# A change to a kernel

A Trainium2 kernel in raw Bass. Each change is traced through the code before it is run; then its result is given, and at the end why.

## The inputs

From the reference program:

~~~python
kernel_name = 'mk_gps_d1_gnn_r16_cd2c35'
~~~

The reference program's inputs, by name, type and shape:

~~~text
x: float32 [625, 1024]
src: int32 [20000]
dst: int32 [20000]
L0_gnn_W_self0: float32 [1024, 1024]
L0_gnn_W_neigh0: float32 [1024, 1024]
L0_gnn_b0: float32 [1024]
L0_gnn_W_self1: float32 [1024, 1024]
L0_gnn_W_neigh1: float32 [1024, 1024]
L0_gnn_b1: float32 [1024]
L0_mix_Wq: float32 [1024, 1024]
L0_mix_Wk: float32 [1024, 1024]
L0_mix_Wv: float32 [1024, 1024]
L0_mix_Wo: float32 [1024, 1024]
L0_mix_bo: float32 [1024]
L0_ffn_router_w: float32 [1024, 8]
L0_ffn_w1: float32 [8, 1024, 1024]
L0_ffn_w2: float32 [8, 1024, 1024]
L0_ffn_shared_gate_up: float32 [1024, 2048]
L0_ffn_shared_down: float32 [1024, 1024]
L0_ffn_shared_gate_w: float32 [1024, 1]
~~~

## The kernel

This version passes the check below. Parts that the changes do not touch are left out, as marked.

~~~python
import concourse.bass as bass
from concourse import mybir
from contextlib import ExitStack
def gps_layer(nc, x, src, dst, w_self0, w_neigh0, b0, w_self1, w_neigh1, b1,
              wq, wk, wv, wo, bo, router_w, w1, w2, gate_up, down, gate_w, out):
    f32, f32r, f16 = mybir.dt.float32, mybir.dt.float32r, mybir.dt.float16
    i32, u32 = mybir.dt.int32, mybir.dt.uint32
    ALU, ACT, AX = mybir.AluOpType, mybir.ActivationFunctionType, mybir.AxisListType
    N, D = x.shape
    E = src.shape[0]
    T = 125
    NT = N // T
    KF = D // 128
    HW = D // 2
    HK = KF // 2
    TP = 628
    TH = TP // 2
    LASTH = N - TH
    DH = 64
    HH = HW // DH
    X = router_w.shape[1]
    XP = X + 2
    B = 256
    BC = B // 128
    MAXB = X + (2 * N - X) // B + 1
    SLOTC = MAXB * BC
    CP = 125
    NC = E // CP
    NG = 5
    CG = NC // NG
    CB = 4
    GB = CG // CB
    OHB = 2
    GP = GB // OHB
    CD = (3, 2, 2, 2)
    DIGIT = 4096.0
    EPS = 1e-5
    assert CG * CP < DIGIT and CG % (CB * OHB) == 0 and NT * T == N and NC * CP == E
    halves = lambda m: [m[:, h * HW:(h + 1) * HW].rearrange("(k p) n -> p k n", p=128) for h in range(2)]
    gate, up = gate_up[:, 0:D], gate_up[:, D:2 * D]
    V, K, Q, O = halves(wv), halves(wk), halves(wq), halves(wo)
    N0, S0, N1, S1 = halves(w_neigh0), halves(w_self0), halves(w_neigh1), halves(w_self1)
    G, U, Dn = halves(gate), halves(up), halves(down)
    STREAM = [V[0], V[1], K[0], K[1], Q[0], Q[1], O[0], O[1], N0[0], S0[0], N0[1], S0[1],
              N1[0], S1[0], N1[1], S1[1], G[0], U[0], G[1], U[1], Dn[0]]
    (J_V, J_K, J_Q, J_O, J_L0, J_L1, J_GU, J_D, J_X) = (0, 2, 4, 6, 8, 12, 16, 20, 21)
    w1v = w1.rearrange("e (k p) n -> p e k n", p=128)
    w2v = w2.rearrange("e (k p) n -> p e k n", p=128)
    RING = 4
    units = [("deg",)]
    KLAG = QLAG = 2
    Q_SPLITS = {0: (5, 0), 1: (5, 1), NT + 1: (6, 0), NT + 3: (6, 1)}
    for m in range(KF + KLAG):
        units += ([("k", m)] if m < KF else []) + ([("ctx", 0)] if m == KF + KLAG - 1 else [])
        units += [("kt", m - KLAG)] if m >= KLAG else []
    units += [("ctx", 1)]
    for m in range(2 * NT + QLAG):
        if m < 2 * NT:
            units += [("q", m)]
        if m >= QLAG:
            units += [("qt", m - QLAG)]
        if m == 2 * NT - 1:
            units += [("at", n) for n in range(HK)]
    units += [("at", n) for n in range(HK, KF)]
    units += [("o", h, i) for h in range(2) for i in range(NT)]
    for h in range(2):
        units += [("g0", h, i) for i in range(NT)] + [("h", h * HK + n) for n in range(HK)]
    for h in range(2):
        units += [("g1", h, i) for i in range(NT)]
        for i in range(NT):
            units += [("x1", h, i)] + ([("x2t", i - 1)] if h and i else [])
    GEARLY = 2
    units += [("gt", 0), ("lg",), ("gt", 1), ("x2t", NT - 1), ("lt",)]
    for h in range(2):
        units += [("gt", h * HK + n) for n in range(HK) if h or n >= GEARLY] + ([("pos",)] if h == 0 else [])
        units += [("up", h * HK + n) for n in range(HK)]
    units += [("xe", s, f) for s in range(BC) for f in range(2)]
    units += [("sd", 0, i) for i in range(NT)]
    U0 = len(units)
    place = {key: n for n, key in enumerate(units)}
    ROWS = [(s, f) for s in range(BC) for f in range(2)]
    FIRST, LATER = ROWS[:2], ROWS[2:]
    block_units = ([("he", n) for n in range(KF // 2)] + [("xe+", s, f) for s, f in FIRST]
                   + [("y", 0, 0)] + [("xe+", s, f) for s, f in LATER]
                   + [("y", h, s) for h in range(2) for s in range(BC)][1:])
    BU = len(block_units) // RING
    assert BU * RING == len(block_units)
    place.update({key: U0 + n for n, key in enumerate(block_units)})
    place.update({("sd", 1, i): U0 + i for i in range(NT)})
    SIDE = 3
    side = []
    for g in range(NG):
        side += ([("v", 0, g - 1)] if g else []) + [("xt", g, 0), ("xt", g, 1)] + ([("v", 1, g - 1)] if g else [])
    side += [("v", 0, NT - 1), ("v", 1, NT - 1)]
    side_place = {key: n for n, key in enumerate(side)}
    assert NG == NT
    slot = lambda key: RING + side_place[key] % SIDE if key in side_place else place[key] % RING
    use = lambda key: side_place[key] // SIDE if key in side_place else place[key] // RING
    last_unit = {J_V: ("v", 0, NT - 1), J_V + 1: ("v", 1, NT - 1), J_GU: ("gt", HK - 1), J_GU + 1: ("up", HK - 1),
                 J_GU + 2: ("gt", KF - 1), J_GU + 3: ("up", KF - 1), J_D: ("sd", 0, NT - 1)}
    for h in range(2):
        last_unit.update({J_K + h: ("k", (h + 1) * HK - 1), J_Q + h: ("q", (h + 1) * NT - 1), J_O + h: ("o", h, NT - 1),
                          J_L0 + 2 * h: ("g0", h, NT - 1), J_L0 + 2 * h + 1: ("h", (h + 1) * HK - 1),
                          J_L1 + 2 * h: ("g1", h, NT - 1), J_L1 + 2 * h + 1: ("x1", h, NT - 1),
                          J_X + h: ("he", (h + 1) * HK // 2 - 1), J_X + 2 + h: ("y", h, BC - 1)})
    assert J_D == J_X - 1 and place[last_unit[J_D]] == U0 - 1
    v_d = nc.dram_tensor("values", (N, D), f32, kind="Internal").ap()
    attn_d = nc.dram_tensor("attn_out", (N, D), f32, kind="Internal").ap()
    xn2_d = nc.dram_tensor("xn2_rows", (N, D), f32, kind="Internal").ap()
    slot_d = nc.dram_tensor("token_of_slot", (SLOTC * 128, 1), u32, kind="Internal").ap()
    y_d = nc.dram_tensor("expert_rows", (SLOTC * 128, D), f32, kind="Internal").ap()
    y_c = y_d.rearrange("(c p) f -> p c f", p=128)
    y_block = lambda c, f0, f1: y_c[:, bass.ds(c, 1), f0:f1].rearrange("p c f -> p (c f)")
    tok = lambda a: a.rearrange("(i p) f -> p i f", p=T)
    tile = lambda i: slice(i * T, (i + 1) * T)
    ctx = ExitStack()
    with ctx:
        sem = lambda name: ctx.enter_context(nc.semaphore(name))
        BASE = (nc.sbuf_base + 31) // 32 * 32
        def at(name, offset, shape, dt):
            return nc.alloc_sbuf_tensor_at(name, shape, dt, offset=BASE + offset)
        HALF = KF * HW * 4
# ... lines 123 to 127 left out
        PAIR = 2 * KF * TP * 4
        RC = R2 + PAIR
        CS = (NT * TP * 4 + 31) // 32 * 32
        VS = (NT * TH * 4 + 31) // 32 * 32
        RCS = 2 * CS
        RG = RC + RCS
        RGS = NT * D * 4
        o_misc = RG + RGS
        w_hi = [at(f"w_hi{b}", o_w + 2 * b * HALF, [128, KF, HW], f32r) for b in range(2)]
        w_lo = [at(f"w_lo{b}", o_w + (2 * b + 1) * HALF, [128, KF, HW], f32r) for b in range(2)]
        w_raw = [at(f"w_raw{b}", o_raw + b * HALF // 2, [128, HK, HW], f32) for b in range(2)]
        xt_hi = at("xt_hi", R1, [128, KF, TP], f32r)
        xt_lo = at("xt_lo", R1 + PAIR // 2, [128, KF, TP], f32r)
# ... lines 141 to 145 left out
        TAIL = R2 + RGS
# ... lines 147 to 157 left out
        XE = KF * B * 4
# ... lines 159 to 180 left out
        def following(name, shape, dt, size):
            t = at(name, off[0], shape, dt)
            off[0] += (shape[1] * (shape[2] if len(shape) > 2 else 1) * size + 31) // 32 * 32
            return t
# ... lines 185 to 243 left out
        ps = [ctx.enter_context(nc.psum_tensor(f"ps{n}", [128, 2, 512], f32)) for n in range(RING)]
        PS = lambda key: ps[slot(key)]
        side_banks = [ps[2][:, 1, :], ps[3][:, 0, :], ps[3][:, 1, :]]
        PB = lambda key: side_banks[slot(key) - RING] if slot(key) >= RING else ps[slot(key)][:, 0, :]
        as32 = lambda ap: ap.bitcast(f32)
        moving = lambda key: PS(key)[:, :, 0:TH]
        def halved(t, k, p=128):
            return t[0:p, k, :].rearrange("p (c n) -> p c n", c=2)
        ready = [sem(f"psum_ready{n}") for n in range(RING + SIDE)]
        free = [sem(f"psum_free{n}") for n in range(RING + SIDE)]
        w_loaded = [sem(f"w_loaded{n}") for n in range(2)]
        hi_done = sem("hi_done")
        lo_done = sem("lo_done")
# ... lines 257 to 295 left out
        results += [("x2t", i, f) for i in range(NT) for f in range(2)]
        results += [("up", n) for n in range(KF)] + [("xe", s, f) for s in range(BC) for f in range(2)]
        nth = {key: n + 1 for n, key in enumerate(results)}
        R0 = len(results)
        block_results = [("he", n) for n in range(KF // 2)] + [("xe+", s, f) for s in range(BC) for f in range(2)]
        nth.update({key: R0 + n + 1 for n, key in enumerate(block_results)})
        BR = len(block_results)
        block = ctx.enter_context(nc.Block())
        @block.sync
        def _(sp):
            sp.dma_start(src_i[:, :], src.rearrange("(p c) -> p c", c=NC)).then_inc(idx_loaded, 16)
            sp.dma_start(dst_i[:, :], dst.rearrange("(p c) -> p c", c=NC)).then_inc(idx_loaded, 16)
            sp.dma_start(x_s[:, :, :], tok(x)).then_inc(x_loaded, 16)
            sp.dma_start(b0_s[:, :], b0.rearrange("(k p) -> p k", p=128),
                         allow_slow_non_contiguous=True).then_inc(b0_loaded, 16)
            def load(job, view):
                for s in range(2):
                    if job > 0:
                        sp.wait_ge(lo_done, 2 * (job - 1) + s + 1)
                    sp.dma_start(w_raw[s][:, :, :], view[:, s * HK:(s + 1) * HK, :]).then_inc(w_loaded[s], 16)
            for job in range(J_X):
                if job == J_O + 1:
                    sp.wait_ge(ready[slot(("at", KF - 1))], use(("at", KF - 1)) + 1)
                    sp.dma_start(bias_o[:, 0, :], bo.partition_broadcast(T)).then_inc(bias_loaded, 16)
                    sp.dma_start(bias_o[:, 1, :], b1.partition_broadcast(T)).then_inc(bias_loaded, 16)
                if job == J_L1 + 2:
                    sp.wait_ge(ready[slot(("h", KF - 1))], use(("h", KF - 1)) + 1)
                    sp.wait_ge(o_stored[0], 16 * NT)
                    sp.wait_ge(o_stored[1], 16 * NT)
                    sp.dma_start(x1[:, :, :], tok(x)).then_inc(x1_loaded, 16)
                    sp.dma_start(part[:, :, :], tok(attn_d)).then_inc(x1_loaded, 16)
                    sp.dma_start(rw_raw[:, :, 0:X], router_w.rearrange("(k p) e -> p k e", p=128)).then_inc(rw_loaded, 16)
                    sp.dma_start(rw_raw[:, :, X:X + 1], gate_w.rearrange("(k p) e -> p k e", p=128),
                                 allow_slow_non_contiguous=True).then_inc(rw_loaded, 16)
                if job == J_GU + 1:
                    sp.wait_ge(ln_done, 2 * NT)
                    sp.dma_start(tok(xn2_d), part[:, :, :]).then_inc(xn2_stored, 16)
                if job == J_Q:
                    sp.wait_ge(cnt_ready, NG)
                    for n in range(2):
                        sp.wait_ge(v_stored[n], 16 * NT)
                    sp.dma_start(v_tok[:, :, :], tok(v_d)).then_inc(v_loaded, 16)
                load(job, STREAM[job])
            sp.wait_ge(table_ready, 1)
            blocks = sp.value_load(table[0:1, 1, 0:1], min_val=1, max_val=MAXB - 1)
            with sp.Fori(0, blocks) as j:
                expert = sp.value_load(table[0:1, 0, bass.ds(j, 1)], min_val=0, max_val=X - 1)
                for i in range(4):
                    for s in range(2):
                        sp.wait_ge(lo_done, j * 8 + (2 * (J_X + i - 1) + s + 1))
                        view = (w1v if i < 2 else w2v)[:, bass.ds(expert, 1), s * HK:(s + 1) * HK,
                                                       (i % 2) * HW:(i % 2 + 1) * HW]
                        sp.dma_start(w_raw[s][:, :, :], view.rearrange("p e k n -> p (e k) n")).then_inc(w_loaded[s], 16)
            for s in range(2):
                sp.wait_ge(lo_done, blocks * 8 + (2 * (J_X - 1) + s + 1))
                sp.dma_start(w_raw[s][:, :, :], Dn[1][:, s * HK:(s + 1) * HK, :]).then_inc(w_loaded[s], 16)
            for i in range(NT):
                for h in range(2):
                    sp.wait_ge(out_ready, 2 * i + h + 1)
                    cols_h = slice(h * HW, (h + 1) * HW)
                    sp.dma_start(out[i * T:(i + 1) * T, cols_h], x1[:, i, cols_h]).then_inc(out_stored, 16)
            sp.wait_ge(out_stored, 16 * 2 * NT)
        @block.gpsimd
        def _(pool):
            nc.gpsimd.iota(iota_n[:, :], [[1, N + 1]], base=0, channel_multiplier=0,
# ... lines 361 to 412 left out
            pool.wait_ge(table_ready, 1)
            blocks = pool.value_load(table[0:1, 1, 0:1], min_val=1, max_val=MAXB - 1)
            nc.gpsimd.tensor_copy(idx2[:, :], cols[:, 0:BC]).then_inc(idx_ready, 1)
            pool.wait_ge(idx_ready, 1)
            for s in range(BC):
                nc.gpsimd.indirect_dma_start(
                    out=xg[:, s, :], out_offset=None, in_=xn2_d,
                    in_offset=bass.IndirectOffsetOnAxis(ap=idx2[:, s:s + 1], axis=0)).then_inc(xg_loaded, 16)
            pool.wait_ge(ready[slot(("up", KF - 1))], use(("up", KF - 1)) + 1)
            pool.wait_ge(prod_done, KF)
            nc.gpsimd.memset(zrow[:, :], 0.0)
            nc.gpsimd.drain().then_inc(zrow_set, 1)
            with pool.Fori(0, blocks) as j:
# ... lines 426 to 428 left out
                for s in range(BC):
                    nc.gpsimd.indirect_dma_start(
                        out=xg[:, s, :], out_offset=None, in_=xn2_d,
                        in_offset=bass.IndirectOffsetOnAxis(ap=idx2[:, s:s + 1], axis=0)).then_inc(xg_loaded, 16)
            pool.wait_ge(xg_loaded, blocks * (16 * BC) + 16 * BC)
            pool.wait_ge(lo_out, blocks * BR + R0)
            for s in range(BC):
                pool.wait_ge(y_stored[s], blocks * 32 + 16)
            pool.sem_inc(gather_clear, 1)
            pool.wait_ge(gather_clear, 1)
# ... lines 439 to 445 left out
        def _(act):
            copy = nc.scalar.copy
            def wait_unit(key, base=None):
                act.wait_ge(ready[slot(key)], use(key) + 1 if base is None else base * BU + (use(key) + 1))
            def split_hi(job, base=None, quarters=(0, 1)):
                b = job % 2
                shift = (lambda v, per: v) if base is None else (lambda v, per: base * per + v)
                if job >= 2:
                    wait_unit(last_unit[job - 2], base)
                for s in quarters:
                    act.wait_ge(w_loaded[s], shift(16 * (job + 1), 64))
                    copy(w_hi[b][:, s * HK:(s + 1) * HK, :], w_raw[s][:, :, :]).then_inc(hi_done, 1)
            def destinations(g, p):
                for b in range(OHB):
                    n = g * GB + p * OHB + b
                    act.wait_ge(oh_free, n + 1)
                    for c in range(CD[p], CB):
                        nc.scalar.activation(away[:, c - CD[p], :], iota_n[:, 0:TH], ACT.Abs,
                                             bias=edge[:, n * CB + c, 1:2], scale=-1.0)
                    nc.scalar.drain()
                    for c in range(CD[p], CB):
                        nc.scalar.activation(dst_oh[:, b * CB + c, :], away[:, c - CD[p], :], ACT.Relu,
                                             bias=edge[:, n * CB + c, 2:3], scale=edge[:, n * CB + c, 3:4])
                    nc.scalar.drain().then_inc(oha_ready, 1)
            act.wait_ge(iotas_set, 1)
            act.wait_ge(edges_set, 1)
            def hi_of(key, out_ap, in_ap, base=None):
                wait_unit(key, base)
                copy(out_ap, in_ap).then_inc(hi_out, 1)
            def normal_hi(i):
                for f in range(2):
                    hi_of(("xt", i, f), xt_hi[:, f * HK:(f + 1) * HK, i * T:(i + 1) * T],
                          PB(("xt", i, f))[:, 0:HK * T].rearrange("p (k t) -> p k t", t=T))
            def values(h, i):
                key = ("v", h, i)
                n = [k for k in side if k[0] == "v"].index(key)
                wait_unit(key)
                if i:
                    act.wait_ge(v_stored[h], 16 * i)
                copy(v_s[:, h, :], PB(key)[0:T, :]).then_inc(v_copied, 1)
                act.wait_ge(v_copied, n + 1)
                nc.scalar.drain().then_inc(free[slot(key)], 1)
                act.dma_start(v_d[i * T:(i + 1) * T, h * HW:(h + 1) * HW], v_s[:, h, :]).then_inc(v_stored[h], 16)
# ... lines 489 to 524 left out
            def keys_back(m):
                key = ("kt", m)
                wait_unit(key)
                copy(k_tok[:, 0:4, m * 128:(m + 1) * 128],
                     PS(key)[0:T, 0, :].rearrange("p (i n) -> p i n", i=4)).then_inc(kt_done, 1)
                copy(k_tok[:, 4, m * 128:(m + 1) * 128], PS(key)[0:T, 1, 0:128]).then_inc(kt_done, 1)
                act.wait_ge(kt_done, 2 * (m + 1))
                nc.scalar.drain().then_inc(free[slot(key)], 1)
# ... lines 533 to 549 left out
            def attention_hi(n):
                hi_of(("at", n), halved(at_hi, n), moving(("at", n)))
# ... lines 552 to 578 left out
            for h in range(2):
                split_hi(J_L0 + 2 * h + 1)
                for i in range(NT):
                    hi_of(("g0", h, i), g_hi[:, i, :], PS(("g0", h, i))[0:T, 0, :])
                split_hi(J_L0 + 2 * h + 2)
                for n in range(HK):
                    if h == 0 and n == 0:
                        act.wait_ge(o_stored[0], 16 * NT)
                        act.wait_ge(o_stored[1], 16 * NT)
                    act.wait_ge(h_relu, h * HK + n + 1)
                    hi_of(("h", h * HK + n), halved(t2_hi, h * HK + n), moving(("h", h * HK + n)))
            for h in range(2):
                split_hi(J_L1 + 2 * h + 1)
                for i in range(NT):
                    hi_of(("g1", h, i), g_hi[:, i, :], PS(("g1", h, i))[0:T, 0, :])
                split_hi(J_L1 + 2 * h + 2)
            act.wait_ge(rw_loaded, 32)
            copy(rw_hi[:, :, :], rw_raw[:, :, :]).then_inc(rwh_done, 1)
            def normal_hi_2(i):
                wait_unit(("x2t", i))
                for f in range(2):
                    copy(t2_hi[:, f * HK:(f + 1) * HK, i * T:(i + 1) * T],
                         PS(("x2t", i))[:, f, 0:HK * T].rearrange("p (k t) -> p k t", t=T)).then_inc(hi_out, 1)
# ... lines 602 to 614 left out
            def gate(n):
                key = ("gt", n)
                wait_unit(key)
                if n == 0:
                    act.wait_ge(xn2_stored, 16)
                if n >= HK:
                    act.wait_ge(prod_done, n - HK + 1)
                nc.scalar.activation(gate_s[:, n % HK, :].rearrange("p (c n) -> p c n", c=2), moving(key),
                                     ACT.Silu).then_inc(gate_done, 1)
                act.wait_ge(gate_done, n + 1)
                nc.scalar.drain().then_inc(free[slot(key)], 1)
# ... lines 626 to 629 left out
            for h in range(2):
                split_hi(J_GU + 2 * h + 1)
                for n in range(h * HK or 1, (h + 1) * HK):
                    gate(n)
                split_hi(J_GU + 2 * h + 2)
                for n in range(HK):
                    act.wait_ge(prod_done, h * HK + n + 1)
                    hi_of(("up", h * HK + n), halved(s_hi, h * HK + n), moving(("up", h * HK + n)))
            for s in range(BC):
                for f in range(2):
                    hi_of(("xe", s, f), xe_hi[:, f * HK:(f + 1) * HK, s * 128:(s + 1) * 128],
                          PS(("xe", s, f))[:, 0, :].rearrange("p (k t) -> p k t", t=128))
            split_hi(J_X)
            act.wait_ge(table_ready, 1)
            blocks = act.value_load(table[0:1, 1, 0:1], min_val=1, max_val=MAXB - 1)
            act.wait_ge(zrow_set, 1)
            for s in range(BC):
                act.dma_start(y_c[:, (MAXB - 1) * BC + s, 0:HW], zrow[:, 0:HW]).then_inc(y_stored[s], 16)
                act.dma_start(y_c[:, (MAXB - 1) * BC + s, HW:D], zrow[:, HW:D]).then_inc(y_rows, 16)
            with act.Fori(blocks, MAXB - 1) as j:
                for s in range(BC):
                    act.dma_start(y_block(j * BC + s, 0, D), zrow[:, :]).then_inc(y_rows, 16)
            with act.Fori(0, blocks) as j:
                for h in range(2):
                    split_hi(J_X + h + 1, j)
                    for n in range(h * HK // 2, (h + 1) * HK // 2):
                        key = ("he", n)
# ... lines 657 to 660 left out
                def rows_hi(s, f):
                    hi_of(("xe+", s, f), xe_hi[:, f * HK:(f + 1) * HK, s * 128:(s + 1) * 128],
                          PS(("xe+", s, f))[:, 0, :].rearrange("p (k t) -> p k t", t=128), j)
                for s, f in FIRST:
                    rows_hi(s, f)
                for h in range(2):
                    split_hi(J_X + 2 + h + 1, j)
                    for s in range(BC):
                        key = ("y", h, s)
                        wait_unit(key, j)
                        act.wait_ge(y_stored[s], j * 32 + (16 * h + 16))
                        copy(y_s[:, s, :], PS(key)[:, 0, :]).then_inc(y_copied, 1)
                        act.wait_ge(y_copied, j * (2 * BC) + (h * BC + s + 1))
                        act.sem_inc(free[slot(key)], 1)
                        act.dma_start(y_block(j * BC + s, h * HW, (h + 1) * HW), y_s[:, s, :]).then_inc(y_stored[s], 16)
                        if h == s == 0:
                            for rows in LATER:
                                rows_hi(*rows)
                act.sem_inc(y_rows, 16 * BC)
        @block.vector
        def _(dve):
            V_ = nc.vector
            def split_lo(job, base=None, quarters=(0, 1)):
                b = job % 2
                for s in quarters:
                    done = 2 * job + s + 1
                    dve.wait_ge(hi_done, done if base is None else base * 8 + done)
                    k = slice(s * HK, (s + 1) * HK)
                    V_.tensor_tensor(w_lo[b][:, k, :], w_raw[s][:, :, :], as32(w_hi[b][:, k, :]),
                                     ALU.subtract).then_inc(lo_done, 1)
            def lo_of(key, out_ap, in_ap, hi_ap, base=None):
                dve.wait_ge(hi_out, nth[key] if base is None else base * BR + nth[key])
                V_.tensor_tensor(out_ap, in_ap, as32(hi_ap), ALU.subtract).then_inc(lo_out, 1)
                dve.wait_ge(lo_out, nth[key] if base is None else base * BR + nth[key])
                dve.sem_inc(free[slot(key)], 1)
            def wait_unit(key, base=None):
                dve.wait_ge(ready[slot(key)], use(key) + 1 if base is None else base * BU + (use(key) + 1))
            def moments(in_ap):
                for c in range(2):
                    V_.bn_stats(st[:, c, :], in_ap[:, c * HW:(c + 1) * HW])
                V_.drain()
                V_.bn_aggr(mv[:, :], st[:, :, :])
                V_.drain()
                V_.tensor_scalar(ve[:, :], mv[:, 1:2], EPS, None, ALU.add).then_inc(ln_var, 1)
# ... lines 705 to 729 left out
            def one_hots(g, p):
                for b in range(OHB):
                    n = g * GB + p * OHB + b
                    dve.wait_ge(oh_free, n + 1)
                    for c in range(CB):
                        e = n * CB + c
                        V_.tensor_scalar(src_oh[:, b * CB + c, :], iota_n[:, :], edge[:, e, 0:1], None, ALU.is_equal)
                        if c < CD[p]:
                            V_.tensor_scalar(dst_oh[:, b * CB + c, :], iota_n[:, 0:TH], edge[:, e, 1:2], edge[:, e, 2:3],
                                             ALU.is_equal, ALU.mult)
                    V_.drain().then_inc(oh_ready, 1)
            def unpack():
                V_.tensor_scalar(ch[:, :, :], cv[:, :, :], 1.0 / DIGIT, -(DIGIT / 2 - 1) / DIGIT, ALU.mult, ALU.add)
                V_.drain()
                V_.scalar_tensor_tensor(cv[:, :, :], ch[:, :, :], -DIGIT, cv[:, :, :], ALU.mult, ALU.add)
                V_.tensor_tensor(c_f[:, :, 1, :], c_f[:, :, 1, :], ch[:, :, :], ALU.add)
                V_.drain()
                V_.tensor_tensor(c_f[:, :, 0, :], c_f[:, :, 0, :], cv[:, :, :], ALU.add)
                V_.drain().then_inc(cv_free, 1)
            dve.wait_ge(iotas_set, 1)
            def transposed_lo(key, lo, hi, i, f, w=T, base=None):
                at_ = (slice(None), slice(f * HK, (f + 1) * HK), slice(i * w, (i + 1) * w))
                lo_of(key, lo[at_], PB(key)[:, 0:HK * w].rearrange("p (k t) -> p k t", t=w), hi[at_], base)
# ... lines 753 to 820 left out
            def attention_lo(n):
                lo_of(("at", n), halved(at_lo, n), moving(("at", n)), halved(at_hi, n))
# ... lines 823 to 875 left out
            def normal_lo_2(i):
                for f in range(2):
                    at_ = (slice(None), slice(f * HK, (f + 1) * HK), tile(i))
                    dve.wait_ge(hi_out, nth[("x2t", i, f)])
                    V_.tensor_tensor(t2_lo[at_], PS(("x2t", i))[:, f, 0:HK * T].rearrange("p (k t) -> p k t", t=T),
                                     as32(t2_hi[at_]), ALU.subtract).then_inc(lo_out, 1)
                V_.drain().then_inc(free[slot(("x2t", i))], 1)
# ... lines 883 to 940 left out
            def shared_lo(h):
                for n in range(h * HK, (h + 1) * HK):
                    key = ("up", n)
                    wait_unit(key)
                    dve.wait_ge(gate_done, n + 1)
                    V_.tensor_tensor(moving(key), moving(key), gate_s[:, n % HK, :].rearrange("p (c n) -> p c n", c=2),
                                     ALU.mult).then_inc(prod_done, 1)
                    lo_of(key, halved(s_lo, n), moving(key), halved(s_hi, n))
            split_lo(J_GU + 1)
            wait_unit(("pos",))
            pos = PS(("pos",))[0:T, 0, 0:NT * X].rearrange("p (i e) -> p i e", e=X)
# ... lines 952 to 985 left out
            V_.drain().then_inc(table_ready, 1)
            for h in range(2):
                if h:
                    split_lo(J_GU + 2 * h + 1)
                split_lo(J_GU + 2 * h + 2)
                shared_lo(h)
            for s in range(BC):
                for f in range(2):
                    transposed_lo(("xe", s, f), xe_lo, xe_hi, s, f, 128)
            def shared_out(h, i, base=None):
                key = ("sd", h, i)
                wait_unit(key, base)
                part_h = x1[:, i, h * HW:(h + 1) * HW]
                V_.scalar_tensor_tensor(part_h, PS(key)[0:T, 0, :], wts[:, 2, i:i + 1], part_h, ALU.mult, ALU.add)
                V_.drain().then_inc(free[slot(key)], 1)
            split_lo(J_X)
            for i in range(NT):
                shared_out(0, i)
            blocks = dve.value_load(table[0:1, 1, 0:1], min_val=1, max_val=MAXB - 1)
            with dve.Fori(0, blocks) as j:
                for h in range(2):
                    split_lo(J_X + h + 1, j)
                    for n in range(h * HK // 2, (h + 1) * HK // 2):
                        key = ("he", n)
                        two = lambda t: t[:, 2 * n:2 * n + 2, :].rearrange("p k n -> p (k n)")
                        lo_of(key, two(he_lo), PS(key)[:, 0, :], two(he_hi), j)
                for s, f in FIRST:
                    transposed_lo(("xe+", s, f), xe_lo, xe_hi, s, f, 128, j)
                split_lo(J_X + 3, j)
                for s, f in LATER:
                    transposed_lo(("xe+", s, f), xe_lo, xe_hi, s, f, 128, j)
                split_lo(J_X + 4, j)
            for i in range(NT):
                for c in range(2):
                    dve.wait_ge(yg_loaded[i][c], 16)
                    V_.scalar_tensor_tensor(x1[:, i, :], y_g[c][:, i, :], wts[:, c, i:i + 1], x1[:, i, :],
                                            ALU.mult, ALU.add)
                    V_.drain()
                V_.drain().then_inc(out_ready, 1)
                shared_out(1, i, blocks)
                V_.drain().then_inc(out_ready, 1)
        @block.tensor
        def _(pe):
            mat = nc.tensor.matmul
            def claim(key, base=None):
                if base is not None:
                    pe.wait_ge(free[slot(key)], base * BU + use(key))
                elif use(key) > 0:
                    pe.wait_ge(free[slot(key)], use(key))
            def passes(out_ap, left, right, start, stop):
                (lh, ll), (rh, rl) = left, right
                mat(out_ap, lh, rh, start=start, stop=False)
                mat(out_ap, lh, rl, start=False, stop=False)
                return mat(out_ap, ll, rh, start=False, stop=stop)
            def weights(job, base=None):
                pe.wait_ge(lo_done, 2 * (job + 1) if base is None else base * 8 + 2 * (job + 1))
                return w_hi[job % 2], w_lo[job % 2]
            def by_tokens(key, out_ap, operand, job, tokens, start=True, stop=True, arrives=None):
                wh, wl = w_hi[job % 2], w_lo[job % 2]
                for k in range(KF):
                    if arrives and arrives(k) is not None:
                        pe.wait_ge(lo_out, arrives(k))
                    last = passes(out_ap, [t[:, k, tokens] for t in operand], (wh[:, k, :], wl[:, k, :]),
                                  start and k == 0, stop and k == KF - 1)
                return last
            def by_features(key, n, operand, job, stop=True, banks=(0, 1)):
                wh, wl = w_hi[job % 2], w_lo[job % 2]
                for c in banks:
                    for k in range(KF):
                        w_cols = slice(n % HK * 128, (n % HK + 1) * 128)
                        last = passes(PS(key)[:, c, 0:TH], (wh[:, k, w_cols], wl[:, k, w_cols]),
                                      [t[:, k, c * TH:(c + 1) * TH] for t in operand], k == 0, stop and k == KF - 1)
                return last
            XT, T2, AT, SH, HE = (xt_hi, xt_lo), (t2_hi, t2_lo), (at_hi, at_lo), (s_hi, s_lo), (he_hi, he_lo)
            pe.wait_ge(iotas_set, 1)
            acc = [ps[n // 2][0:T, n % 2, 0:TH] for n in range(NT)]
            def transposes(key, source, count, width, ins, base=None):
                claim(key, base)
                for a in range(count):
                    last = nc.tensor.transpose(PB(key)[:, a * width:(a + 1) * width], source(a), ident[0:ins, 0:ins])
                last.then_inc(ready[slot(key)], 1)
            def values(h, i):
                key = ("v", h, i)
                weights(J_V + h)
                pe.wait_ge(lo_out, nth[("xt", i, 1)])
                claim(key)
                by_tokens(key, PB(key)[0:T, :], XT, J_V + h, tile(i)).then_inc(ready[slot(key)], 1)
            def count(g, lo, hi):
                with pe.Fori(lo, hi) as c:
                    for b in range(OHB):
                        pe.wait_ge(oh_ready, c * OHB + (g * GB + b + 1))
                        pe.wait_ge(oha_ready, c * OHB + (g * GB + b + 1))
                        for e in range(b * CB, (b + 1) * CB):
                            for n in range(NT):
                                last = mat(acc[n], src_oh[:, e, n * T:(n + 1) * T], dst_oh[:, e, :], start=False, stop=False)
                        last.then_inc(oh_free, 1)
# ... lines 1082 to 1110 left out
            def context(c):
                pe.wait_ge(kt_done, 2 * (c + 1) * HK)
                if c == 0:
                    pe.wait_ge(v_loaded, 16)
                key = ("ctx", c)
                claim(key)
                for p in range(HK):
                    m = c * HK + p
                    for i in range(NT):
                        last = mat(PS(key)[:, 0, p * 128:(p + 1) * 128], k_tok[:, i, m * 128:(m + 1) * 128],
                                   v_tok[:, i, m * 128:(m + 1) * 128], start=i == 0, stop=i == NT - 1)
                last.then_inc(ready[slot(key)], 1)
            def keys_back(m):
                key = ("kt", m)
                pe.wait_ge(k_expd, m + 1)
                claim(key)
                for i in range(NT):
                    last = nc.tensor.transpose(PS(key)[0:T, i // 4, i % 4 * 128:(i % 4 + 1) * 128],
                                               k_exp[:, m % 2, tile(i)], ident[:, :])
                last.then_inc(ready[slot(key)], 1)
            for m in range(KF + KLAG):
                if m < KF:
# ... lines 1133 to 1135 left out
                    claim(key)
                    by_features(key, m, XT, J_K + m // HK).then_inc(ready[slot(key)], 1)
                if m == KF + KLAG - 1:
                    context(0)
# ... lines 1140 to 1142 left out
            def attend(n):
                key = ("at", n)
                pe.wait_ge(ctx_done, 2)
                pe.wait_ge(qt_done, NT if n < HK else 2 * NT)
                claim(key)
                for c in range(2):
                    last = mat(PS(key)[:, c, 0:TH], ctx_s[:, n, :], q_t[n // HK][:, n % HK, c * TH:(c + 1) * TH], start=True, stop=True)
                last.then_inc(ready[slot(key)], 1)
            for m in range(2 * NT + QLAG):
                if m < 2 * NT:
# ... lines 1153 to 1155 left out
                    claim(key)
                    by_tokens(key, PS(key)[0:T, 0, :], XT, J_Q + m // NT, tile(m % NT)).then_inc(ready[slot(key)], 1)
                if m >= QLAG:
                    n = m - QLAG
# ... lines 1160 to 1193 left out
            def normal_across(i):
                key = ("x2t", i)
                pe.wait_ge(ln_done, NT + i + 1)
                claim(key)
                for k in range(KF):
                    last = nc.tensor.transpose(PS(key)[:, k // HK, k % HK * T:(k % HK + 1) * T],
                                               part[:, i, k * 128:(k + 1) * 128], ident[0:T, 0:T])
                last.then_inc(ready[slot(key)], 1)
            for h in range(2):
# ... lines 1203 to 1210 left out
                for i in range(NT):
# ... lines 1212 to 1218 left out
                    last.then_inc(ready[slot(key)], 1)
                    if h and i:
                        normal_across(i - 1)
            assert TH <= (NT - 2) * T
            weights(J_GU)
            def gates(n, c):
                if c == 0:
                    claim(("gt", n))
                last = by_features(("gt", n), n, T2, J_GU, banks=(c,))
                if c == 1:
                    last.then_inc(ready[slot(("gt", n))], 1)
            def logits(c):
                for k in range(KF):
                    last = passes(PS(("lg",))[0:XP, c, 0:TH], (rw_hi[:, k, :], rw_lo[:, k, :]),
                                  [t[:, k, c * TH:(c + 1) * TH] for t in T2], k == 0, k == KF - 1)
                return last
# ... lines 1235 to 1252 left out
            for h in range(2):
                for a, name in enumerate(("gt", "up")):
                    job = J_GU + 2 * h + a
                    weights(job)
                    for n in range(GEARLY if job == J_GU else h * HK, (h + 1) * HK):
                        key = (name, n)
                        claim(key)
                        by_features(key, n, T2, job).then_inc(ready[slot(key)], 1)
                    if h == 0 and a == 0:
                        key = ("pos",)
                        pe.wait_ge(m_ready, 1)
# ... lines 1264 to 1268 left out
                            mat(out_ap, tri[:, 0:T], mm[:, i, :], start=i == 0, stop=True)
                        for i in range(NT):
                            last = mat(PS(key)[0:T, 1, 0:X], ones16[:, 0:T], mm[:, i, :], start=i == 0, stop=i == NT - 1)
                        last.then_inc(ready[slot(key)], 1)
            pe.wait_ge(xg_loaded, 16 * BC)
            for s in range(BC):
                for f in range(2):
                    transposes(("xe", s, f), lambda a: xg[:, s, (f * HK + a) * 128:(f * HK + a + 1) * 128], HK, 128, 128)
            pe.wait_ge(lo_out, nth[("up", KF - 1)])
            def shared_out(h, job, base=None):
                weights(job, base)
                for i in range(NT):
                    key = ("sd", h, i)
                    claim(key, base)
                    by_tokens(key, PS(key)[0:T, 0, :], SH, job, tile(i)).then_inc(ready[slot(key)], 1)
            shared_out(0, J_D)
            pe.wait_ge(table_ready, 1)
            blocks = pe.value_load(table[0:1, 1, 0:1], min_val=1, max_val=MAXB - 1)
            with pe.Fori(0, blocks) as j:
                pe.wait_ge(lo_out, j * BR + R0)
                for h in range(2):
                    wh, wl = weights(J_X + h, j)
                    for n in range(h * HK // 2, (h + 1) * HK // 2):
                        key = ("he", n)
                        claim(key, j)
# ... lines 1294 to 1300 left out
                def rows_across(s, f):
                    transposes(("xe+", s, f), lambda a: xg[:, s, (f * HK + a) * 128:(f * HK + a + 1) * 128],
                               HK, 128, 128, j)
                for s, f in FIRST:
                    rows_across(s, f)
                for h in range(2):
                    weights(J_X + 2 + h, j)
                    for s in range(BC):
                        key = ("y", h, s)
                        claim(key, j)
                        by_tokens(key, PS(key)[:, 0, :], HE, J_X + h, slice(s * 128, (s + 1) * 128),
                                  arrives=(lambda k: j * BR + nth[("he", k // 2)] if k % 2 == 0 and k >= KF // 2 else None)
                                  if h == s == 0 else None).then_inc(ready[slot(key)], 1)
                        if h == s == 0:
                            for rows in LATER:
                                rows_across(*rows)
            shared_out(1, J_X, blocks)
_INS = ['x', 'src', 'dst', 'L0_gnn_W_self0', 'L0_gnn_W_neigh0', 'L0_gnn_b0', 'L0_gnn_W_self1', 'L0_gnn_W_neigh1',
        'L0_gnn_b1', 'L0_mix_Wq', 'L0_mix_Wk', 'L0_mix_Wv', 'L0_mix_Wo', 'L0_mix_bo', 'L0_ffn_router_w', 'L0_ffn_w1',
        'L0_ffn_w2', 'L0_ffn_shared_gate_up', 'L0_ffn_shared_down', 'L0_ffn_shared_gate_w']
def kernel(**inputs):
    import numpy as _np
    import concourse.bacc as _bacc
    from concourse import mybir as _mybir
    from concourse.bass_utils import run_bass_kernel_spmd as _run
    nc = _bacc.Bacc("TRN2", target_bir_lowering=False, num_devices=1)
    arrays, args = {}, []
    for name in _INS:
        a = _np.ascontiguousarray(inputs[name])
        arrays[f"in_{name}"] = a
        args.append(nc.dram_tensor(f"in_{name}", a.shape, _mybir.dt.from_np(a.dtype), kind="ExternalInput").ap())
    shape = arrays["in_x"].shape
    args.append(nc.dram_tensor("out_0", shape, _mybir.dt.float32, kind="ExternalOutput").ap())
# ... lines 1334 to 1337 left out
~~~

## The check

Each version is built for the chip and then run in the instruction-level simulator with its race detector on. The run must end, and the outputs must be finite and agree with the reference within bounds. A version can fail by a data race, a semaphore race, a deadlock, NaN or inf, wrong values, a read of memory that it has not written, or a refusal by the build. The simulator fills memory that was never written with NaN and refuses most reads of bytes that still belong to an earlier tile.

## Change 1, to the kernel above

~~~diff
--- before.py
+++ after.py
@@ -42,8 +42,8 @@
     N0, S0, N1, S1 = halves(w_neigh0), halves(w_self0), halves(w_neigh1), halves(w_self1)
     G, U, Dn = halves(gate), halves(up), halves(down)
     STREAM = [V[0], V[1], K[0], K[1], Q[0], Q[1], O[0], O[1], N0[0], S0[0], N0[1], S0[1],
-              N1[0], S1[0], N1[1], S1[1], G[0], U[0], G[1], U[1], Dn[0]]
-    (J_V, J_K, J_Q, J_O, J_L0, J_L1, J_GU, J_D, J_X) = (0, 2, 4, 6, 8, 12, 16, 20, 21)
+              N1[0], S1[0], N1[1], S1[1], G[0], U[0], G[1], U[1]]
+    (J_V, J_K, J_Q, J_O, J_L0, J_L1, J_GU, J_X) = (0, 2, 4, 6, 8, 12, 16, 20)
     w1v = w1.rearrange("e (k p) n -> p e k n", p=128)
     w2v = w2.rearrange("e (k p) n -> p e k n", p=128)
     RING = 4
@@ -75,7 +75,6 @@
         units += [("gt", h * HK + n) for n in range(HK) if h or n >= GEARLY] + ([("pos",)] if h == 0 else [])
         units += [("up", h * HK + n) for n in range(HK)]
     units += [("xe", s, f) for s in range(BC) for f in range(2)]
-    units += [("sd", 0, i) for i in range(NT)]
     U0 = len(units)
     place = {key: n for n, key in enumerate(units)}
     ROWS = [(s, f) for s in range(BC) for f in range(2)]
@@ -86,7 +85,7 @@
     BU = len(block_units) // RING
     assert BU * RING == len(block_units)
     place.update({key: U0 + n for n, key in enumerate(block_units)})
-    place.update({("sd", 1, i): U0 + i for i in range(NT)})
+    place.update({("sd", h, i): U0 + h * NT + i for h in range(2) for i in range(NT)})
     SIDE = 3
     side = []
     for g in range(NG):
@@ -97,13 +96,13 @@
     slot = lambda key: RING + side_place[key] % SIDE if key in side_place else place[key] % RING
     use = lambda key: side_place[key] // SIDE if key in side_place else place[key] // RING
     last_unit = {J_V: ("v", 0, NT - 1), J_V + 1: ("v", 1, NT - 1), J_GU: ("gt", HK - 1), J_GU + 1: ("up", HK - 1),
-                 J_GU + 2: ("gt", KF - 1), J_GU + 3: ("up", KF - 1), J_D: ("sd", 0, NT - 1)}
+                 J_GU + 2: ("gt", KF - 1), J_GU + 3: ("xe", BC - 1, 1)}
     for h in range(2):
         last_unit.update({J_K + h: ("k", (h + 1) * HK - 1), J_Q + h: ("q", (h + 1) * NT - 1), J_O + h: ("o", h, NT - 1),
                           J_L0 + 2 * h: ("g0", h, NT - 1), J_L0 + 2 * h + 1: ("h", (h + 1) * HK - 1),
                           J_L1 + 2 * h: ("g1", h, NT - 1), J_L1 + 2 * h + 1: ("x1", h, NT - 1),
                           J_X + h: ("he", (h + 1) * HK // 2 - 1), J_X + 2 + h: ("y", h, BC - 1)})
-    assert J_D == J_X - 1 and place[last_unit[J_D]] == U0 - 1
+    assert place[last_unit[J_X - 1]] == U0 - 1
     v_d = nc.dram_tensor("values", (N, D), f32, kind="Internal").ap()
     attn_d = nc.dram_tensor("attn_out", (N, D), f32, kind="Internal").ap()
     xn2_d = nc.dram_tensor("xn2_rows", (N, D), f32, kind="Internal").ap()
@@ -346,9 +345,10 @@
                         view = (w1v if i < 2 else w2v)[:, bass.ds(expert, 1), s * HK:(s + 1) * HK,
                                                        (i % 2) * HW:(i % 2 + 1) * HW]
                         sp.dma_start(w_raw[s][:, :, :], view.rearrange("p e k n -> p (e k) n")).then_inc(w_loaded[s], 16)
-            for s in range(2):
-                sp.wait_ge(lo_done, blocks * 8 + (2 * (J_X - 1) + s + 1))
-                sp.dma_start(w_raw[s][:, :, :], Dn[1][:, s * HK:(s + 1) * HK, :]).then_inc(w_loaded[s], 16)
+            for h in range(2):
+                for s in range(2):
+                    sp.wait_ge(lo_done, blocks * 8 + (2 * (J_X + h - 1) + s + 1))
+                    sp.dma_start(w_raw[s][:, :, :], Dn[h][:, s * HK:(s + 1) * HK, :]).then_inc(w_loaded[s], 16)
             for i in range(NT):
                 for h in range(2):
                     sp.wait_ge(out_ready, 2 * i + h + 1)
@@ -639,7 +639,6 @@
                 for f in range(2):
                     hi_of(("xe", s, f), xe_hi[:, f * HK:(f + 1) * HK, s * 128:(s + 1) * 128],
                           PS(("xe", s, f))[:, 0, :].rearrange("p (k t) -> p k t", t=128))
-            split_hi(J_X)
             act.wait_ge(table_ready, 1)
             blocks = act.value_load(table[0:1, 1, 0:1], min_val=1, max_val=MAXB - 1)
             act.wait_ge(zrow_set, 1)
@@ -677,6 +676,7 @@
                             for rows in LATER:
                                 rows_hi(*rows)
                 act.sem_inc(y_rows, 16 * BC)
+            split_hi(J_X + 1, blocks)
         @block.vector
         def _(dve):
             V_ = nc.vector
@@ -992,15 +992,12 @@
             for s in range(BC):
                 for f in range(2):
                     transposed_lo(("xe", s, f), xe_lo, xe_hi, s, f, 128)
-            def shared_out(h, i, base=None):
+            def shared_out(h, i, base):
                 key = ("sd", h, i)
                 wait_unit(key, base)
                 part_h = x1[:, i, h * HW:(h + 1) * HW]
                 V_.scalar_tensor_tensor(part_h, PS(key)[0:T, 0, :], wts[:, 2, i:i + 1], part_h, ALU.mult, ALU.add)
                 V_.drain().then_inc(free[slot(key)], 1)
-            split_lo(J_X)
-            for i in range(NT):
-                shared_out(0, i)
             blocks = dve.value_load(table[0:1, 1, 0:1], min_val=1, max_val=MAXB - 1)
             with dve.Fori(0, blocks) as j:
                 for h in range(2):
@@ -1015,6 +1012,9 @@
                 for s, f in LATER:
                     transposed_lo(("xe+", s, f), xe_lo, xe_hi, s, f, 128, j)
                 split_lo(J_X + 4, j)
+            split_lo(J_X + 1, blocks)
+            for i in range(NT):
+                shared_out(0, i, blocks)
             for i in range(NT):
                 for c in range(2):
                     dve.wait_ge(yg_loaded[i][c], 16)
@@ -1275,13 +1275,12 @@
                 for f in range(2):
                     transposes(("xe", s, f), lambda a: xg[:, s, (f * HK + a) * 128:(f * HK + a + 1) * 128], HK, 128, 128)
             pe.wait_ge(lo_out, nth[("up", KF - 1)])
-            def shared_out(h, job, base=None):
+            def shared_out(h, job, base):
                 weights(job, base)
                 for i in range(NT):
                     key = ("sd", h, i)
                     claim(key, base)
                     by_tokens(key, PS(key)[0:T, 0, :], SH, job, tile(i)).then_inc(ready[slot(key)], 1)
-            shared_out(0, J_D)
             pe.wait_ge(table_ready, 1)
             blocks = pe.value_load(table[0:1, 1, 0:1], min_val=1, max_val=MAXB - 1)
             with pe.Fori(0, blocks) as j:
@@ -1314,7 +1313,8 @@
                         if h == s == 0:
                             for rows in LATER:
                                 rows_across(*rows)
-            shared_out(1, J_X, blocks)
+            shared_out(0, J_X, blocks)
+            shared_out(1, J_X + 1, blocks)
 _INS = ['x', 'src', 'dst', 'L0_gnn_W_self0', 'L0_gnn_W_neigh0', 'L0_gnn_b0', 'L0_gnn_W_self1', 'L0_gnn_W_neigh1',
         'L0_gnn_b1', 'L0_mix_Wq', 'L0_mix_Wk', 'L0_mix_Wv', 'L0_mix_Wo', 'L0_mix_bo', 'L0_ffn_router_w', 'L0_ffn_w1',
         'L0_ffn_w2', 'L0_ffn_shared_gate_up', 'L0_ffn_shared_down', 'L0_ffn_shared_gate_w']
~~~

### Trace

1. The hunks in order.
   - STREAM loses Dn[0], J_D disappears, and J_X goes from 21 to 20.
   - `units` loses the five ("sd", 0, i), so U0 falls by 5.
   - Both sd halves get places U0..U0+9.
   - `last_unit[J_GU + 3]` becomes ("xe", 1, 1), and the assert changes.
   - SP loads Dn[0] and Dn[1] after the block loop.
   - ACT drops `split_hi(J_X)` before the loop and gains `split_hi(J_X + 1, blocks)` after it.
   - DVE drops `split_lo(J_X)` and the early `shared_out(0, i)`; both kinds of work return after the loop.
   - PE moves the first `shared_out` after the loop, with job J_X, and the second takes J_X+1.

2. Constants. PS rows of 512 are copied into HW-wide tiles, so HW=512, D=1024, KF=8, HK=4. NT=5, T=125, BC=2, RING=4. Block units: he 4, xe+ 4, y 4, which is 12, so BU=3. The J values 0, 2, 4, 6, 8, 12, 16, 20 match a STREAM of 20 entries (jobs 0..19).

3. Is job 20 split exactly once before the loop, now that the explicit calls are gone? ACT's loop `split_hi(J_GU + 2 * h + 2)` at h=1 gives 16+4=20=J_X. DVE's `split_lo(J_GU + 2 * h + 2)` at h=1 is also 20. So the removed calls would have been a second split; the counts stay at hi_done=42 and lo_done=42 after job 20.

4. Can this earlier split hang? Job 20 is now an expert load, which SP issues only after `sp.wait_ge(table_ready, 1)`. ACT waits in `split_hi(20)` for w_loaded 16*21 before it handles the up units of h=1. DVE's `V_.drain().then_inc(table_ready, 1)` stands before its `for h in range(2)` loop, so it does not depend on those units. SP's first block load waits for lo_done ≥ 2*19+s+1 = 39 or 40, from `split_lo(19)`, which DVE runs before `split_lo(20)`. `split_hi(19)` precedes 20 on ACT. For gt 4..7 ACT waits for prod_done 1..4, produced by `shared_lo(0)`, earlier on DVE. The chain table → load → hi 20 → lo 20 → up 4 has no back edge.

5. Job 20's buffer: `wait_unit(last_unit[18])` is ("gt", 7). Buffer 0 held job 18, whose last reader is gt 7, so w_hi[0] is free.

6. In the loop, `split_hi(J_X + 1, j)` is job 21, buffer 1, and waits on last_unit[19] = ("xe", 1, 1), place U0-1.
   - j=0: ready ≥ use+1. Job 19's last reader is up 7, and xe (1,1) is a later PE instruction; the Trainium skill states that matmuls start and complete in program order, so up 7 has finished.
   - j≥1: the threshold j*3+use(U0-1)+1 equals the signal of place U0+11 in trip j-1, which is y(1,1), the last reader of job 23.
   - Is the assert true? The xe units are listed s, then f, so the last is (1,1) at U0-1. It holds.
   Job 22 waits he 1, job 23 he 3, job 24 y(0,1): the last readers of jobs 20, 21 and 22.

7. After the loop, blocks=b. SP for h=0 waits lo_done ≥ 8b+38+s+1, the lo part of the last job 23. For h=1 it waits 8b+40+s+1. DVE's last `split_lo(J_X + 4, b-1)` ends at 8(b-1)+48+2 = 8b+42, so both quarters get there. w_raw[s] is thus overwritten only after its lo part has read it.

8. w_loaded counts: 20 stream loads, 4b block loads, then Dn[0] as number 4b+21 and Dn[1] as 4b+22. ACT's last trip, job 24 with base b-1, waits 64(b-1)+16*25 = 64b+336 = 16*(4b+21), which is Dn[0]. The new `split_hi(21, blocks)` waits 64b+352 = 16*(4b+22), which is Dn[1]. Each load is held back by lo_done of the previous one on that semaphore, so no two loads can fill one count.

9. The new `split_hi(21, blocks)` overwrites w_hi[1] after ready ≥ 3b+use(U0-1)+1, meaning y(1,1) of the last block. ACT has already drained and stored the y units in its loop, so PE is not waiting for ACT there. DVE's `split_lo(21, blocks)` waits hi_done 8b+43 and 8b+44, and inherits that order before it writes w_lo[1].

10. PE: `shared_out(0, J_X, blocks)` waits lo_done ≥ 8b+42 and reads buffer 20%2=0, which holds Dn[0]. `shared_out(1, J_X + 1, blocks)` waits 8b+44 and reads buffer 1, Dn[1]. In the block, y of job J_X+h in `by_tokens` keeps the parity of J_X+2+h.

11. PSUM rotation. Is any slot claimed too early? sd(0,0) at U0 claims free ≥ 3b+U0//4, that is, after xe+ at U0+8 of the last block, freed by DVE. sd(0,1) follows y(0,1), freed by ACT's `sem_inc`; sd(0,3) follows y(1,1). sd(0,4) at U0+4 follows sd(0,0); sd(1,0) at U0+5 follows sd(0,1). DVE frees sd(0,0..4) before its final loop, so PE can reach sd(1,3) and beyond. sd(1,4) at U0+9 needs sd(1,0) freed, which DVE does at i=0. Every increment of a free semaphore follows a ready that followed the previous claim, so changing freer between DVE and ACT does not leave two increments unordered.

12. The removed early sd units carried waits: sd freed slots and kept PE before the loop. `pe.wait_ge(lo_out, j * BR + R0)` still orders the xe rows, and `pe.wait_ge(lo_out, nth[("up", KF - 1)])` still stands for SH. R0 does not include sd, so the result counts are unchanged.

13. x1: `shared_out(0, i, blocks)` updates half 0 and drains before the y_g additions; the first out_ready comes after those and a drain, so half 0 leaves complete. Half 1 follows after its own update and drain. Only fp32 addition order changes.

14. Do the gathered y_g rows lie over something that sd(0) now reads late? The offsets are left out. s_hi, s_lo and wts were already read after the gather's waits by sd(1), and so was buffer 1; buffer 0 is new as a late reader. The pool's waits, xg_loaded, lo_out through the last xe+ and y_stored, point to xg, xe and he as what is reused (8+16+16 KiB, exactly two y_g tiles of 20 KiB). This is inference, and the only open item.

15. Weighing: the riskiest new access is buffer 0 holding Dn[0] while the gather runs, supported by step 14's inference; the expert load now needed before up 4 is closed by `table_ready` preceding the h loop. All counts agree in the first, later and final trips. The forecast is a pass.

Verdict before the run: it passes the check (chance of passing: 88 in 100).

### Result

The version passed the check. It also gave the right result on a Trainium2 chip.

## Why change 1 passed

A near version failed with a data race:

~~~text
RaceCondition: Single-core race (core 0)
READ(w_raw0_53) without proper synchronization with prior op WRITE(w_raw0_53) that updates w_loaded0 to 352, but this READ only waited on w_loaded0 >= 336. The prior op is SDMA packets on HWDGE queue of SP (qSPDynamicHW) engines 0,1,2,3,4,5,6,7,8,9,10,11,12,13,14,15 (#54 on engine 0).
[cut]
~~~

From that version to this one:

~~~diff
--- before.py
+++ after.py
@@ -640,5 +640,4 @@
                     hi_of(("xe", s, f), xe_hi[:, f * HK:(f + 1) * HK, s * 128:(s + 1) * 128],
                           PS(("xe", s, f))[:, 0, :].rearrange("p (k t) -> p k t", t=128))
-            split_hi(J_X)
             act.wait_ge(table_ready, 1)
             blocks = act.value_load(table[0:1, 1, 0:1], min_val=1, max_val=MAXB - 1)
@@ -1000,5 +999,4 @@
                 V_.scalar_tensor_tensor(part_h, PS(key)[0:T, 0, :], wts[:, 2, i:i + 1], part_h, ALU.mult, ALU.add)
                 V_.drain().then_inc(free[slot(key)], 1)
-            split_lo(J_X)
             blocks = dve.value_load(table[0:1, 1, 0:1], min_val=1, max_val=MAXB - 1)
             with dve.Fori(0, blocks) as j:
~~~

The weakest place is the first use of job 20. With `J_X` now 20, `split_hi(J_GU + 2 * h + 2)` at h=1 already means 16+2+2=20, the first expert load, and DVE's `split_lo` there matches. The change removes the explicit `split_hi(J_X)` and `split_lo(J_X)`, so each load is split once.

The near version kept both calls. The first split of job 20 waits for w_loaded 16*21=336 and its lo part raises lo_done to 41. That satisfies SP's wait for the next load, 2*(20+1-1)+0+1=41, so SP refills `w_raw[0]` and takes w_loaded0 to 352. The second `split_hi(J_X)` still asks only for 336 and reads `w_raw[0]` meanwhile. That is the message's READ, likely this ACT copy, which "only waited on w_loaded0 >= 336" against a WRITE to 352. The deciding rule comes from the code's counts and the message: a staging buffer released by lo_done may not be read again under the old threshold.

In the earlier passing kernel the same explicit calls were right: `J_X` was 21, the h=1 call split job 20 (`J_D`), and the explicit call split 21.

After the loop, `split_hi(J_X + 1, blocks)` waits for 64b+352, exactly the Dn[1] load, and the last trip takes Dn[0] at 64b+336.

The trace in hindsight. The forecast was right. Step 3 decided it: the h=1 split is already job 20, so the removed calls would have been "a second split". Steps 7 and 8 give correct counts for both Dn loads.

Step 13 is false: "Only fp32 addition order changes". Half 0 still adds sd(0), then y_g[0], then y_g[1], as before, and half 1 still adds y_g[0], y_g[1], then sd(1); neither order changes. Step 9 is false in "already drained and stored the y units": ACT waits on y_copied with no drain in the printed y loop, and the last block's two h=1 stores are only issued, since earlier ones are awaited through y_stored. Its conclusion, that PE is not waiting for ACT there, holds.

Step 14 rested on left-out offsets and the pool's waits; the result shows no harm from overlapping y_g tiles in the run made.

To carry over. When a job is dropped from a numbered load stream, recompute which job every surviving split call now names, and check that each load of the staging buffer is split once. A repeated split waits on an old count while the next load may already be overwriting the buffer.
